# A change to a kernel

A Trainium2 kernel in raw Bass. Each change is traced through the code before it is run; then its result is given, and at the end why.

## The inputs

From the reference program:

~~~python
kernel_name = 'mk_prb_d1_jaxref_r8_8cc22e'
~~~

The reference program's inputs, by name, type and shape:

~~~text
L0_attn_x: float32 [32, 256, 128]
L0_attn_Wq: float32 [128, 128]
L0_attn_Wk: float32 [128, 128]
L0_attn_Wv: float32 [128, 256]
L0_attn_Wg: float32 [128, 256]
L0_attn_Wgk: float32 [128, 4]
L0_attn_bgk: float32 [4]
L0_attn_Wo: float32 [256, 128]
L0_attn_gnorm_w: float32 [64]
L0_ffn_gate_w: float32 [128, 8]
L0_ffn_w1: float32 [8, 128, 512]
L0_ffn_b1: float32 [8, 512]
L0_ffn_w2: float32 [8, 512, 128]
L0_ffn_b2: float32 [8, 128]
~~~

## The kernel

This version passes the check below. Parts that the changes do not touch are left out, as marked.

~~~python
from contextlib import ExitStack
import concourse.bass as bass
from concourse import mybir
ALU = mybir.AluOpType
ACT = mybir.ActivationFunctionType
AX = mybir.AxisListType
F32 = mybir.dt.float32
BF16 = mybir.dt.bfloat16
I32 = mybir.dt.int32
F32R = mybir.dt.float32r
P = 128
LN_EPS = 1e-5
# ... lines 13 to 16 left out
def inside(i, j, d, n):
    return not isinstance(i, int) or 0 <= i * 2 + j + d < n
class Chain:
    def __init__(self, eng, sem, per_step):
        self.eng, self.sem, self.per_step = eng, sem, per_step
# ... lines 22 to 30 left out
def build_layer(nc, x, Wq, Wk, Wv, Wg, Wgk, bgk, Wo, gnorm_w, gate_w, w1, b1, w2, b2, out):
    SEQS, SEQ, D = x.shape
    TOKENS = SEQS * SEQ
    TILES = TOKENS // P
    H = Wgk.shape[1]
    DK = Wq.shape[1] // H
    DV = Wv.shape[1] // H
    HV = H * DV
    EXP, _, FF = w1.shape
    FC = FF // P
    NL = EXP + H
    assert D == P and H * DK == P and SEQ == 2 * P and HV == 2 * P and FF == 4 * P
    GT = 4
    GROUPS = TILES // GT
    SUPER = GROUPS // 4
# ... lines 46 to 48 left out
    LS = P // GT
# ... lines 50 to 60 left out
    KC = TE // P
# ... lines 62 to 68 left out
    with ExitStack() as ctx:
# ... lines 70 to 73 left out
        def sem(name):
            return ctx.enter_context(nc.semaphore(name))
# ... lines 76 to 81 left out
        before = sb("before", [P, P], BF16)
# ... lines 83 to 94 left out
        wq_sb = sb("wq_sb", [P, H * DK])
        wk_sb = sb("wk_sb", [P, H * DK])
        wvg_sb = sb("wvg_sb", [P, 2 * HV])
        w_hi = sb("w_hi", [P, 2 * H * DK + 2 * HV], F32R)
        w_lo = sb("w_lo", [P, 2 * H * DK + 2 * HV], F32R)
        wr_sb = sb("wr_sb", [P, NL])
        wr_pad = sb("wr_pad", [P, GT, P + LS])
# ... lines 102 to 107 left out
        xT_all = sb("xT_all", [P, SEQS, SEQ])
        w2_sb = xT_all[:, 0:EXP * FC * D // SEQ, :].rearrange("p s n -> p (s n)").rearrange("p (e c d) -> p e c d", c=FC, d=D)
# ... lines 110 to 127 left out
        e_k = sb("e_k", [P, TILES, H])
# ... lines 129 to 132 left out
        onehot = sb("onehot", [P, TILES, EXP], BF16)
        count = sb("count", [P, KC], BF16)
# ... lines 135 to 146 left out
        x_hi = [sb(f"x_hi{j}", [P, SEQ], F32R) for j in range(2)]
        x_lo = [sb(f"x_lo{j}", [P, SEQ], F32R) for j in range(2)]
        gcB = [sb(f"gcB{j}", [P, 2 * H, P]) for j in range(2)]
        E = [sb(f"E{j}", [P, 2, H * P]) for j in range(2)]
        qb = sb("qb", [P, 2, SEQ])
        eqB = [sb(f"eqB{j}", [P, P]) for j in range(2)]
        qe = [sb(f"qe{j}", [P, P]) for j in range(2)]
        kT = sb("kT", [P, SEQ])
# ... lines 155 to 157 left out
        kd = sb("kd", [P, H * DK])
# ... lines 159 to 176 left out
        psQK = ps("psQK", [P, 512])
# ... lines 178 to 183 left out
        x_loaded = [sem(f"x_loaded{g}") for g in range(GROUPS)]
# ... lines 185 to 190 left out
        eqB_loaded = [sem(f"eqB_loaded{j}") for j in range(2)]
# ... lines 192 to 199 left out
        xT_copied = sem("xT_copied")
# ... lines 201 to 210 left out
        dve_route = sem("dve_route")
        act_decay = sem("act_decay")
        pe_decay = sem("pe_decay")
        ex_ready = sem("ex_ready")
        count_ready = sem("count_ready")
        total_ready = sem("total_ready")
        slot_ready = sem("slot_ready")
        slot_read = sem("slot_read")
        blank_made = sem("blank_made")
        first_consts = sem("first_consts")
        band_step = sem("band_step")
        first_band = sem("first_band")
        band_made = sem("band_made")
        dve_late = sem("dve_late")
        wo_scaled = sem("wo_scaled")
        sort_cleared = sem("sort_cleared")
        placed = sem("placed")
        w_split = sem("w_split")
        hi_ready = sem("hi_ready")
        lo_ready = sem("lo_ready")
        qk_ready = sem("qk_ready")
        vg_ready = sem("vg_ready")
        a_ready = sem("a_ready")
# ... lines 234 to 239 stand in the diff
        qk_copied = sem("qk_copied")
        v_copied = sem("v_copied")
        th_ready = sem("th_ready")
        sq_ready = sem("sq_ready")
        e_ready = sem("e_ready")
        oT_copied = sem("oT_copied")
        dve_ms = sem("dve_ms")
        p_ready = sem("p_ready")
        kd_ready = sem("kd_ready")
        og_ready = sem("og_ready")
        dve_on = sem("dve_on")
        s_copied = sem("s_copied")
        gate_ready = sem("gate_ready")
        res_ready = sem("res_ready")
        e_masked = sem("e_masked")
        rms_ready = sem("rms_ready")
        tick = sem("tick")
        sidx_ready = sem("sidx_ready")
        xgn_ready = sem("xgn_ready")
        xgT_ps_ready = sem("xgT_ps_ready")
        xgT_copied = sem("xgT_copied")
        w_copied = sem("w_copied")
        h_ready = sem("h_ready")
        gelu_done = sem("gelu_done")
        y_ready = sem("y_ready")
        dve_y = sem("dve_y")
        STATS_N = 2 * UT + 1
        DECAY_N = 6
        W_LOADS = 1 + EXP * (1 + FC)
        MS_N, Y_N = 2, 2
        LAST = SEQS - 1
        block = ctx.enter_context(nc.Block())
        @block.sync
# ... lines 273 to 286 stand in the diff
                sp.dma_start(cleared[:, k:k + 1, :, :].rearrange("p a n c -> p (a n) c"), blank[:]).then_inc(sort_cleared, 16)
            gc_rows = gc_dram.rearrange("(a p) t -> p a t", p=P)
            eq_rows = eq_dram.rearrange("(a p) t -> p a t", p=P)
            def store_decays(a):
                sp.wait_ge(act_decay, a * DECAY_N + 4)
                sp.dma_start(gc_rows[:, a, :], gcT[:, a, :]).then_inc(gc_stored[a], 16)
                sp.wait_ge(act_decay, a * DECAY_N + 5)
                sp.dma_start(eq_rows[:, a, :], eqT[:, a, :]).then_inc(eq_stored[a], 16)
            store_decays(0)
            sp.wait_ge(gc_stored[0], 16)
            def load_gc(i, j):
                s = i * 2 + j
                sp.dma_start(gcB[j][:].rearrange("p h t -> p (h t)"),
                             gc_dram[bass.ds(s * 2 * H, 2 * H), :].rearrange("r t -> (r t)").partition_broadcast(P)).then_inc(gcB_loaded[j], 16)
            def load_eq(i, j):
                s = i * 2 + j
                sp.dma_start(eqB[j][:], eq_dram[bass.ds((s * 2 + 1) * H, H), :].unsqueeze(1).to_broadcast([H, DK, P])).then_inc(eqB_loaded[j], 16)
            def store_res(i, j):
# ... lines 305 to 315 stand in the diff
                    sp.wait_ge(qe_ready, s + 1)
                    load_eq(i + 1, j)
                if inside(i, j, -3, SEQS):
                    store_res(*turn(i, j, -3, 2))
                if inside(i, j, 2, SEQS):
                    sp.wait_ge(e_ready, s + 1)
                    load_gc(i + 1, j)
            sp.wait_ge(blank_made, 2)
            step(0, 0)
            clear(0)
            clear(1)
            step(0, 1)
            store_decays(1)
            clear(2)
            clear(3)
            step(1, 0)
            sp.dma_start(w1b[:, :, FF + FC:WB], b2.partition_broadcast(P)).then_inc(w_loaded, 16)
            step(1, 1)
            sp.wait_ge(gc_stored[1], 16)
# ... lines 335 to 347 left out
            sp.wait_ge(hi_ready, EXP * FC * D // SEQ)
            sp.wait_ge(lo_ready, EXP * FC * D // SEQ)
# ... lines 350 to 358 left out
            def load_block(i, j):
                b = i * R + j
                if not (isinstance(i, int) and i == 0):
# ... lines 362 to 378 left out
        def _(pool):
# ... lines 380 to 396 left out
            nc.gpsimd.memset(blank[:, :, D + 1:D + 2], float(TOKENS)).then_inc(blank_made, 1)
# ... lines 398 to 417 left out
            for h in range(H):
                pool.wait_ge(pool_consts, c[0])
                const(nc.gpsimd.memset(headmask[h * DK:(h + 1) * DK, h * DV:(h + 1) * DV], 1.0))
                const(nc.gpsimd.memset(qmask[h * DK:(h + 1) * DK, h % 2:h % 2 + 1], float(DK) ** -0.5))
# ... lines 422 to 484 left out
        def _(pe):
            def transpose_x(g):
                pe.wait_ge(x_loaded[g], 16)
                if g >= 2:
                    pe.wait_ge(xT_copied, g - 1)
                for k in range(GT):
                    last = nc.tensor.transpose(psA[:, g % 2, k * P:(k + 1) * P], x_all[:, g * GT + k, 0:D], ident[:])
                last.then_inc(xt_ps_ready, 1)
# ... lines 493 to 495 left out
            def centre_w():
                pe.wait_ge(proj_loaded, 4 * 16)
                nc.tensor.matmul(psQK[:, 0:P], centre[:], wq_sb[:], start=True, stop=True)
                nc.tensor.matmul(psQK[:, P:2 * P], centre[:], wk_sb[:], start=True, stop=True)
# ... lines 500 to 502 left out
            def logits(g):
                S, q = divmod(g, GT)
                pe.wait_ge(xT_copied, g + 1)
                if g == 0:
                    pe.wait_ge(wr_padded, 1)
                if q == 0 and S >= 2:
                    pe.wait_ge(lgT_copied, S)
                last = nc.tensor.matmul(ps_lgT[S][:], wr_flat[:, q * P:(q + 1) * P], xT_flat[:, g * GT * P:(g + 1) * GT * P],
                                        start=(q == 0), stop=(q == GT - 1))
                if q == GT - 1:
                    last.then_inc(lgT_ps_ready, 1)
            def logits_back(S):
                pe.wait_ge(lgT_copied, S + 1)
                if S >= 1:
                    pe.wait_ge(lg_copied, S)
                if S == 2:
                    pe.wait_ge(act_decay, 5)
                    pe.wait_ge(dve_route, ROUTE["gdiff0"])
                    pe.wait_ge(b1_copied, 1)
                for k in range(GT):
                    last = nc.tensor.transpose(ps_lg[S][:, k * P:(k + 1) * P], lgT[S % 2][:, k * P:(k + 1) * P], ident[:])
                last.then_inc(lg_ps_ready, 1)
            def decay_sums(a):
                pe.wait_ge(dve_route, ROUTE[f"g{a}"])
                pe.wait_ge(act_decay, a * DECAY_N + 3)
# ... lines 528 to 538 left out
            oh = onehot[:].rearrange("p t e -> p (t e)")
            def count_tokens():
                pe.wait_ge(dve_route, ROUTE["onehot"])
                for a in range(KC):
                    last = nc.tensor.matmul(psT[:, 2 * P + a:2 * P + a + 1], oh[:, a * P:(a + 1) * P], onesb[:, 0:1], start=True, stop=True)
                last.then_inc(count_ready, 1)
            def count_totals():
                pe.wait_ge(dve_route, ROUTE["count"])
                pe.wait_ge(band_made, 1)
                for a in range(KC):
                    last = nc.tensor.matmul(psT[:, 2 * P:2 * P + EXP], count_bc[:, a, :], band[:, BAND - EXP:BAND], start=(a == 0), stop=(a == KC - 1))
                last.then_inc(total_ready, 1)
            def slots(n):
                at = slice(n * TE // 2, (n + 1) * TE // 2)
                pe.wait_ge(dve_route, ROUTE["count"])
                nc.tensor.matmul(psT[:, 2 * P:4 * P], before[:], oh[:, at], start=True, stop=False)
                for a in range(KC):
                    b = (KC - 1 - a) * P + n * TE // 2
                    last = nc.tensor.matmul(psT[:, 2 * P:4 * P], count_bc[:, a, :], band[:, b:b + TE // 2], start=False, stop=(a == KC - 1))
                last.then_inc(slot_ready, 1)
            def proj_qk(i, j):
                s = i * 2 + j
                pe.wait_ge(hi_ready, s + 1)
                pe.wait_ge(lo_ready, s + 1)
# ... lines 563 to 569 stand in the diff
                last.then_inc(qk_ready, 1)
            def proj_vg(i, j):
                s = i * 2 + j
                parts = [(x_hi[j], w_hi), (x_hi[j], w_lo), (x_lo[j], w_hi)]
                if not (isinstance(i, int) and s == 0):
                    pe.wait_ge(v_copied, s)
                    pe.wait_ge(th_ready, s)
                    pe.wait_ge(gate_ready, s)
                for k in range(2):
                    for n, (xp, wp) in enumerate(parts):
                        last = nc.tensor.matmul(psVG[:, k, :], xp[:, k * P:(k + 1) * P], wp[:, 2 * P:], start=(n == 0), stop=(n == 2))
                last.then_inc(vg_ready, 1)
            def scores(i, j):
                s = i * 2 + j
                pe.wait_ge(qk_copied, s + 1)
                nc.tensor.transpose(psKS[:, 0:P], kT[:, 0:P], ident[:]).then_inc(k0_ready, 1)
                if not (isinstance(i, int) and s == 0):
                    pe.wait_ge(p_ready, s * 2)
                for k in range(2):
                    for r in range(2):
                        rows_r = slice(r * 2 * DK, (r + 1) * 2 * DK)
                        last = nc.tensor.matmul(psA[:, r, k * SEQ:(k + 1) * SEQ].rearrange("p (b t) -> p b t", b=2), kT[rows_r, k * P:(k + 1) * P], qb[rows_r, :, k * P:(k + 1) * P],
# ... lines 592 to 599 left out
            def own_half(i, j, k):
# ... lines 601 to 603 left out
                for h in range(H):
                    last = nc.tensor.matmul(psO[:, k * HV + h * DV:k * HV + (h + 1) * DV], pr[:, h // 2, k * SEQ + h % 2 * P:k * SEQ + (h % 2 + 1) * P],
# ... lines 606 to 608 left out
            def outputs(i, j):
                s = i * 2 + j
                if not (isinstance(i, int) and s == 0):
# ... lines 612 to 614 left out
                pe.wait_ge(qe_ready, s + 1)
                nc.tensor.matmul(psO[:, HV:2 * HV], qe[j][:], S_sb[:], start=False, stop=False, skip_group_check=True)
                own_half(i, j, 1).then_inc(o_ready, 1)
            def transpose_on(i, j):
                s = i * 2 + j
                pe.wait_ge(dve_on, (s + 1))
                if not (isinstance(i, int) and s == 0):
# ... lines 622 to 631 left out
                        last = nc.tensor.matmul(psT[:, k * D:(k + 1) * D], oT[:, 2 * k + a, :], wo_sb[:, a, :],
                                                start=(a == 0), stop=(a == 1))
                last.then_inc(wo_ready, 1)
            def step(i, j, extra=None):
                if inside(i, j, 0, SEQS):
                    scores(i, j)
                if inside(i, j, 1, SEQS):
                    proj_qk(*turn(i, j, 1, 2))
                    proj_vg(*turn(i, j, 1, 2))
                if inside(i, j, 0, SEQS):
                    state(i, j)
                if inside(i, j, -2, SEQS):
                    project_out(*turn(i, j, -2, 2))
                if extra:
                    extra()
                if inside(i, j, 0, SEQS):
                    outputs(i, j)
                if inside(i, j, -1, SEQS):
                    transpose_on(*turn(i, j, -1, 2))
# ... lines 651 to 657 stand in the diff
            pe.wait_ge(first_consts, 6)
            centre_wr()
            transpose_x(2)
            logits(0)
            transpose_x(3)
            logits(1)
            logits(2)
            transpose_x(4)
            logits(3)
            centre_w()
            for g in range(4, 7):
                transpose_x(g + 1)
                logits(g)
            logits(7)
            logits_back(0)
            transpose_x(8)
# ... lines 674 to 705 stand in the diff
            proj_qk(1, 0)
            proj_vg(1, 0)
            decay_sums(1)
            state(0, 1)
            outputs(0, 1)
            pe.wait_ge(act_decay, DECAY_N + 5)
            pe.wait_ge(dve_route, ROUTE["gdiff1"])
            transpose_on(0, 0)
            pe.wait_ge(wo_scaled, 2)
            step(1, 0, extra=count_tokens)
            step(1, 1, extra=count_totals)
            step(2, 0, extra=lambda: slots(0))
            step(2, 1, extra=lambda: slots(1))
            with pe.Fori(3, SEQS // 2 - 1) as i:
                for j in range(2):
                    step(i, j)
            last = SEQS // 2 - 1
            step(last, 0)
            psXT = [psQK, psKS]
            psY = [psA[:, 0, :], psA[:, 1, :]]
            def transpose_rows(i, j):
                b = i * R + j
                pe.wait_ge(xgn_ready, b + 1)
                if not (isinstance(i, int) and b < 2):
                    pe.wait_ge(xgT_copied, b - 1)
                nc.tensor.transpose(psXT[j % 2][:, 0:P], xgn[j % 4][:], ident[:]).then_inc(xgT_ps_ready, 1)
            def layer1(i, j):
# ... lines 733 to 735 left out
                if not (isinstance(i, int) and b < 2):
# ... lines 737 to 741 left out
            def layer2(i, j, e):
                b = i * R + j
                pe.wait_ge(gelu_done, b + 1)
                if isinstance(i, int) and b < 2:
# ... lines 746 to 755 left out
            def block_step(i, j, back=True):
# ... lines 757 to 759 left out
                if not (isinstance(i, int) and i * R + j + 1 >= BLOCKS):
# ... lines 761 to 766 left out
            pe.wait_ge(qe_ready, SEQS)
# ... lines 768 to 791 left out
        def _(act):
# ... lines 793 to 801 left out
            def copy_xT(g):
                act.wait_ge(xt_ps_ready, g + 1)
                nc.scalar.copy(xT_flat[:, g * GT * P:(g + 1) * GT * P], psA[:, g % 2, :]).then_inc(xT_copied, 1)
            def pad_wr():
                act.wait_ge(wr_centred, 1)
                act.wait_ge(first_consts, 6)
                for q in range(GT):
                    last = nc.scalar.copy(wr_pad[:, q, 0:NL], psVG[:, 1, 0:NL])
                last.then_inc(wr_padded, 1)
            def w_high():
                act.wait_ge(w_centred, 1)
                nc.scalar.copy(w_hi[:, 0:2 * P], psQK[:, 0:2 * P]).then_inc(w_hi_ready, 1)
# ... lines 814 to 816 left out
            def copy_lgT(S):
                act.wait_ge(lgT_ps_ready, S + 1)
                if S >= 2:
                    act.wait_ge(lg_ps_ready, S - 1)
                nc.scalar.copy(lgT[S % 2], ps_lgT[S][:]).then_inc(lgT_copied, 1)
            def copy_lg(S):
                act.wait_ge(lg_ps_ready, S + 1)
                n = GT * GT
                nc.scalar.copy(lg[:, S * n:(S + 1) * n, :].rearrange("p (g k) n -> p g k n", k=GT),
                               psT[:].rearrange("p (k g n) -> p g k n", g=GT, n=LS)[:, :, :, 0:NL]).then_inc(lg_copied, 1)
            def log_gate(a):
                act.wait_ge(dve_route, ROUTE[f"az{a}"])
                nc.scalar.activation(ez[:], az[:], ACT.Exp, scale=-1.0).then_inc(act_decay, 1)
                act.wait_ge(act_decay, a * DECAY_N + 1)
                nc.scalar.activation(l1[:], ez[:], ACT.Ln, bias=one_col[:, 0:1]).then_inc(act_decay, 1)
                act.wait_ge(dve_stats, (a + 1) * STATS_N * TILES // UT // 2)
                nc.scalar.activation(lnv[:], vpe[:, a * HT:(a + 1) * HT].unsqueeze(2).to_broadcast([P, HT, H]), ACT.Ln).then_inc(act_decay, 1)
            def decay_rows(a):
                act.wait_ge(pe_decay, a + 1)
                nc.scalar.copy(gcT[:, a, :], psT[:, 0:P]).then_inc(act_decay, 1)
            def decay_exps(a):
                nc.scalar.activation(eqT[:, a, :], psT[:, 0:P], ACT.Exp).then_inc(act_decay, 1)
            def decay_keys(a):
                act.wait_ge(dve_route, ROUTE[f"gdiff{a}"])
                nc.scalar.activation(e_k[:, a * HT:(a + 1) * HT, :].rearrange("p t h -> p (t h)"), gdiff[:, a * HC:(a + 1) * HC], ACT.Exp).then_inc(act_decay, 1)
# ... lines 842 to 844 left out
            def soft_exps():
                act.wait_ge(dve_route, ROUTE["dr"])
                nc.scalar.activation(ex[:], d_all[:], ACT.Exp).then_inc(ex_ready, 1)
            ngcf = ngc[:].rearrange("p t h -> p (t h)")
            def copy_qk(i, j):
                s = i * 2 + j
                act.wait_ge(qk_ready, s + 1)
                if not (isinstance(i, int) and s == 0):
                    act.wait_ge(k0_ready, s)
                    act.wait_ge(a_ready, s * 2)
                for b in range(2):
                    nc.scalar.activation(qb[:, b, :], psQK[:, 0:SEQ], ACT.Identity, scale=qmask[:, b:b + 1])
                nc.scalar.copy(kT[:], psQK[:, SEQ:2 * SEQ]).then_inc(qk_copied, 1)
            def tanh(i, j):
                s = i * 2 + j
                act.wait_ge(vg_ready, s + 1)
                if not (isinstance(i, int) and s == 0):
# ... lines 862 to 866 left out
            def copy_v(i, j):
                s = i * 2 + j
                act.wait_ge(vg_ready, s + 1)
                if not (isinstance(i, int) and s < 2):
                    act.wait_ge(o_ready, s - 1)
                nc.scalar.copy(v_sb[j][:], psVG[:, :, 0:HV]).then_inc(v_copied, 1)
            def exp_dec(i, j):
                s = i * 2 + j
                act.wait_ge(gcB_loaded[j], (i + 1) * 16)
                if not (isinstance(i, int) and s < 2):
# ... lines 877 to 882 left out
            def square(i, j):
                s = i * 2 + j
                act.wait_ge(o_ready, s + 1)
                if not (isinstance(i, int) and s == 0):
                    act.wait_ge(dve_ms, (s - 1) * MS_N + 1)
                nc.scalar.activation(sq[:].rearrange("p k n -> p (k n)"), psO[:], ACT.Square).then_inc(sq_ready, 1)
            def copy_oT(i, j):
                s = i * 2 + j
                act.wait_ge(oT_ps_ready, s + 1)
                if not (isinstance(i, int) and s == 0):
                    act.wait_ge(wo_ready, s)
                nc.scalar.copy(oT[:].rearrange("p a t -> p (a t)"), psT[:]).then_inc(oT_copied, 1)
            def split_hi(i, j):
                s = i * 2 + j
                nc.scalar.copy(x_hi[j][:], xT_all[:, bass.ds(s, 1), :].rearrange("p a n -> p (a n)")).then_inc(hi_ready, 1)
            def step(i, j):
                if inside(i, j, 1, SEQS):
                    split_hi(*turn(i, j, 1, 2))
                if inside(i, j, 0, SEQS):
                    exp_dec(i, j)
                if inside(i, j, -1, SEQS):
                    square(*turn(i, j, -1, 2))
                if inside(i, j, -2, SEQS):
                    copy_oT(*turn(i, j, -2, 2))
                if inside(i, j, 1, SEQS):
                    copy_qk(*turn(i, j, 1, 2))
                    tanh(*turn(i, j, 1, 2))
                    copy_v(*turn(i, j, 1, 2))
# ... lines 911 to 955 stand in the diff
            copy_v(1, 0)
            decay_rows(1)
            decay_exps(1)
            decay_keys(1)
            step(1, 0)
            step(1, 1)
            soft_exps()
            with act.Fori(2, SEQS // 2 - 1) as i:
                for j in range(2):
                    step(i, j)
            last = SEQS // 2 - 1
            for j in range(2):
                step(last, j)
            psXT = [psQK, psKS]
            def copy_rows(i, j):
                b = i * R + j
                act.wait_ge(xgT_ps_ready, b + 1)
                if not (isinstance(i, int) and b < 2):
                    act.wait_ge(h_ready, b - 1)
                nc.scalar.copy(xgT[j % 2][:], psXT[j % 2][:, 0:P]).then_inc(xgT_copied, 1)
            def gelu(i, j):
                b = i * R + j
                act.wait_ge(h_ready, b + 1)
                if not (isinstance(i, int) and b < 2):
                    act.wait_ge(y_ready, b - 1)
                if isinstance(i, int) and b < 2:
# ... lines 982 to 986 left out
            def block_step(i, j):
                if not (isinstance(i, int) and i * R + j + 1 >= BLOCKS):
# ... lines 989 to 1009 left out
        def _(dve):
            c_stats = Chain(dve, dve_stats, STATS_N)
            def statistics(u):
                c_stats.begin(u)
                for g in range(u * UT // GT, (u + 1) * UT // GT):
                    dve.wait_ge(x_loaded[g], 16)
                    for k in range(GT):
                        t = g * GT + k
                        c_stats.up(nc.vector.bn_stats(stats[u % 2][:, t % UT, :], x_all[:, t, 0:D]))
                c_stats.wait()
                dve.sem_inc(tick, 1)
                for k in range(UT):
                    c_stats.up(nc.vector.bn_aggr(mv[:, u * UT + k, :], stats[u % 2][:, k, :]))
                c_stats.wait()
                c_stats.up(nc.vector.tensor_scalar(vpe[:, u * UT:(u + 1) * UT], mv[:, u * UT:(u + 1) * UT, 1], LN_EPS, None, ALU.add))
                c_stats.end()
            def split_lo(i, j):
                s = i * 2 + j
                dve.wait_ge(hi_ready, s + 1)
                nc.vector.tensor_tensor(x_lo[j][:], xT_all[:, bass.ds(s, 1), :].rearrange("p a n -> p (a n)"), x_hi[j][:].bitcast(F32), ALU.subtract).then_inc(lo_ready, 1)
            c = Chain(dve, dve_route, 0)
            c.begin(0)
            def then(ins, name=None):
                c.up(ins)
                if name:
                    assert ROUTE[name] == c.n, (name, c.n)
# ... lines 1036 to 1040 left out
            def w_low():
                dve.wait_ge(w_hi_ready, 1)
                nc.vector.tensor_tensor(w_lo[:, 0:2 * P], psQK[:, 0:2 * P], w_hi[:, 0:2 * P].bitcast(F32), ALU.subtract).then_inc(w_split, 1)
                dve.wait_ge(w_hi_ready, 3)
                nc.vector.tensor_tensor(w_lo[:, 2 * P:2 * P + HV], psVG[:, 0, 0:HV], w_hi[:, 2 * P:2 * P + HV].bitcast(F32), ALU.subtract).then_inc(w_split, 1)
                nc.vector.scalar_tensor_tensor(w_lo[:, 2 * P + HV:], psVG[:, 0, HV:2 * HV], 0.5, w_hi[:, 2 * P + HV:].bitcast(F32), ALU.mult, ALU.subtract).then_inc(w_split, 1)
            def decay_logits(a):
                half = slice(a * HT, (a + 1) * HT)
                dve.wait_ge(lg_copied, 2 * a + 2)
                dve.wait_ge(rstd_ready, (a + 1) * TILES // UT // 2)
                then(nc.vector.tensor_tensor(z[:], lg[:, half, EXP:NL], bc(rstd[:, half].unsqueeze(2), [P, HT, H]), ALU.mult))
                then(nc.vector.tensor_tensor(z[:], z[:], bc(bgk_bc[:].unsqueeze(1), [P, HT, H]), ALU.add))
                then(nc.vector.scalar_tensor_tensor(az[:], zf, -1.0, zf, ALU.mult, ALU.max), f"az{a}")
            def decay_gates(a):
                dve.wait_ge(act_decay, a * DECAY_N + 2)
                then(nc.vector.scalar_tensor_tensor(g_half[:], zf, 0.0, l1[:], ALU.min, ALU.subtract), f"g{a}")
            def decay_terms(a):
                n = ngc[:, a * HT:(a + 1) * HT, :].rearrange("p t h -> p (t h)")
                dve.wait_ge(pe_decay, a + 1)
                dve.wait_ge(act_decay, a * DECAY_N + 5)
                dve.wait_ge(b1_copied, 1)
                then(nc.vector.scalar_tensor_tensor(n, psT[:, P:P + HC], -1.0, lnvf, ALU.mult, ALU.subtract))
                then(nc.vector.tensor_tensor(gdiff[:, a * HC:(a + 1) * HC], psT[:, 2 * P:2 * P + HC], n, ALU.add), f"gdiff{a}")
            def router_logits(a):
                t = a * HT
                m, d, l = lmax[:, t:t + HT], d_all[:, t:t + HT, :], lg[:, t:t + HT, 0:EXP]
                then(nc.vector.tensor_reduce(m, l, AX.X, ALU.max))
                then(nc.vector.tensor_tensor(d, l, bc(m.unsqueeze(2), [P, HT, EXP]), ALU.subtract))
            def choose(a):
                t = a * HT
                v, m = val[:, t:t + HT, :], vmax[:, t:t + HT]
                then(nc.vector.scalar_tensor_tensor(v, d_all[:, t:t + HT, :], 0.0, bc(rev[:].unsqueeze(1), [P, HT, EXP]), ALU.is_equal, ALU.mult))
                then(nc.vector.tensor_reduce(m, v, AX.X, ALU.max))
                then(nc.vector.tensor_tensor(onehot[:, t:t + HT, :], v, bc(m.unsqueeze(2), [P, HT, EXP]), ALU.is_equal), "onehot" if a else None)
            def scale_logits():
                dve.wait_ge(rstd_ready, TILES // UT)
                then(nc.vector.tensor_tensor(d_all[:], d_all[:], bc(rstd[:].unsqueeze(2), [P, TILES, EXP]), ALU.mult), "dr")
            def make_band():
                nc.vector.tensor_scalar(band_i[:], band_i[:], EXP - 1, None, ALU.bitwise_and).then_inc(band_step, 1)
                dve.wait_ge(band_step, 1)
                nc.vector.tensor_scalar(band[:], band_i[:], 0, None, ALU.is_equal).then_inc(first_band, 1)
            def read_counts():
                dve.wait_ge(count_ready, 1)
                then(nc.vector.tensor_copy(count[:], psT[:, 2 * P:2 * P + KC]))
            def spread_counts():
                then(nc.vector.tensor_copy(count_bc[:], bc(count[:].unsqueeze(2), [P, KC, P])), "count")
            def read_totals():
                dve.wait_ge(total_ready, 1)
                then(nc.vector.tensor_scalar(tot_i[:], psT[:, 2 * P:2 * P + EXP], float(P - 1), None, ALU.add))
            def block_starts():
# ... lines 1091 to 1096 left out
                then(nc.vector.tensor_scalar(base[:], cb[a][:, EXP - 1:2 * EXP - 1], float(P), None, ALU.mult))
# ... lines 1098 to 1103 left out
            def positions():
                dve.wait_ge(slot_read, 2)
                then(nc.vector.tensor_tensor(slot_f[:], slot_f[:], onehot[:], ALU.mult))
                then(nc.vector.tensor_reduce(pos[:], slot_f[:], AX.X, ALU.add), "all")
# ... lines 1108 to 1113 left out
            def row_terms():
                late(nc.vector.tensor_copy(x_all[:, :, D + 1], ids[:]))
                late(nc.vector.scalar_tensor_tensor(x_all[:, :, D + 3], mv[:, :, 0], -1.0, rstd[:], ALU.mult, ALU.mult))
# ... lines 1117 to 1120 left out
                late(nc.vector.tensor_copy(pos_i[:], pos[:]))
            def scale_wo():
                dve.wait_ge(small_loaded, SMALL * 16)
                for a in range(2):
                    nc.vector.tensor_scalar(wo_sb[:, a, :], wo_raw[:, a, :], gn_col[:, 0:1], float(DV) ** 0.5, ALU.mult, ALU.mult).then_inc(wo_scaled, 1)
            def block_experts():
                late(nc.vector.tensor_copy(iota_f[:], iota_i[:]))
                late(nc.vector.tensor_tensor(isge[:], bc(iota_f[:, 0:BLOCKS].unsqueeze(2), [P, BLOCKS, EXP - 1]),
                                             bc(upto_e[:, 0:EXP - 1].unsqueeze(1), [P, BLOCKS, EXP - 1]), ALU.is_ge))
                late(nc.vector.tensor_reduce(be_f[:], isge[:], AX.X, ALU.add))
                late(nc.vector.tensor_copy(be[:], be_f[:]))
            c_ms = Chain(dve, dve_ms, MS_N)
            def mean_square(i, j):
                s = i * 2 + j
                c_ms.begin(s)
                dve.wait_ge(sq_ready, s + 1)
                c_ms.up(nc.vector.tensor_reduce(ms[:], sq[:].rearrange("p k (h d) -> p (k h) d", d=DV), AX.X, ALU.add))
                c_ms.wait()
                if not (isinstance(i, int) and s == 0):
                    dve.wait_ge(rms_ready, s)
# ... lines 1141 to 1146 stand in the diff
                dve.wait_ge(qk_copied, s + 1)
                if not (isinstance(i, int) and s < 2):
                    dve.wait_ge(o_ready, s - 1)
                nc.vector.scalar_tensor_tensor(qe[j][:], psQK[:, P:SEQ], float(DK) ** -0.5, eqB[j][:], ALU.mult, ALU.mult).then_inc(qe_ready, 1)
            def probs(i, j):
                s = i * 2 + j
                dve.wait_ge(e_masked, s + 1)
                if not (isinstance(i, int) and s == 0):
                    dve.wait_ge(o_ready, s)
                for r in range(2):
                    dve.wait_ge(a_ready, s * 2 + r + 1)
                    nc.vector.tensor_tensor(pr[:, r, :].rearrange("p (k n) -> p k n", k=2), psA[:, r, :].rearrange("p (k n) -> p k n", k=2),
                                            E[j][:, :, r * SEQ:(r + 1) * SEQ], ALU.mult).then_inc(p_ready, 1)
            def decay_k(i, j):
                s = i * 2 + j
                dve.wait_ge(k0_ready, s + 1)
                nc.vector.tensor_tensor(kd[:].rearrange("p (h d) -> p h d", d=DK), psKS[:, 0:P].rearrange("p (h d) -> p h d", d=DK),
                                        bc(e_k[:, bass.ds(s * 2, 1), :].rearrange("p a h -> p (a h)").unsqueeze(2), [P, H, DK]), ALU.mult).then_inc(kd_ready, 1)
            def gated(i, j):
                s = i * 2 + j
                dve.wait_ge(sq_ready, s + 1)
                nc.vector.tensor_tensor(og[:].rearrange("p k n -> p (k n)"), psO[:], gate[j][:].rearrange("p k n -> p (k n)"), ALU.mult).then_inc(og_ready, 1)
            def normed(i, j):
# ... lines 1170 to 1172 left out
                if not (isinstance(i, int) and s == 0):
                    dve.wait_ge(oT_ps_ready, s)
                nc.vector.tensor_tensor(on[:].rearrange("p k (h d) -> p (k h) d", d=DV), og[:].rearrange("p k (h d) -> p (k h) d", d=DV),
                                        bc(rms[:].unsqueeze(2), [P, 2 * H, DV]), ALU.mult).then_inc(dve_on, 1)
            def copy_state(i, j):
                s = i * 2 + j
                dve.wait_ge(s_ready, s + 1)
                if not (isinstance(i, int) and s == 0):
                    dve.wait_ge(o_ready, s)
                nc.vector.tensor_tensor(S_sb[:], psKS[:, HV:2 * HV], headmask[:], ALU.mult).then_inc(s_copied, 1)
            def make_gate(i, j):
# ... lines 1184 to 1186 left out
                nc.vector.scalar_tensor_tensor(gate[j][:], th[:], 1.0, psVG[:, :, HV:2 * HV], ALU.add, ALU.mult).then_inc(gate_ready, 1)
            def residual(i, j):
                s = i * 2 + j
                dve.wait_ge(wo_ready, s + 1)
                if not (isinstance(i, int) and s < 2):
# ... lines 1192 to 1194 left out
            def step(i, j, aside=None, read=None):
# ... lines 1196 to 1198 left out
                if inside(i, j, 1, SEQS):
                    split_lo(*turn(i, j, 1, 2))
                if aside:
                    aside()
                if inside(i, j, -1, SEQS):
                    mean_square(*turn(i, j, -1, 2))
                if inside(i, j, 0, SEQS):
                    decay_k(i, j)
                    probs(i, j)
                if inside(i, j, -1, SEQS):
                    gated(*turn(i, j, -1, 2))
                if inside(i, j, 0, SEQS):
                    copy_state(i, j)
                if inside(i, j, -1, SEQS):
                    normed(*turn(i, j, -1, 2))
                if inside(i, j, 1, SEQS):
                    scale_q(*turn(i, j, 1, 2))
                if read:
                    read()
                if inside(i, j, -2, SEQS):
                    residual(*turn(i, j, -2, 2))
            for u in range(4):
# ... lines 1221 to 1262 stand in the diff
            step(2, 0, aside=block_starts, read=lambda: read_slots(0))
            step(2, 1, aside=row_terms, read=lambda: read_slots(1))
            step(3, 0, aside=positions)
            step(3, 1, aside=sort_data)
            step(4, 0, aside=block_experts)
            step(4, 1)
            c_late.end()
            with dve.Fori(5, SEQS // 2 - 1) as i:
                for j in range(2):
                    step(i, j)
            last = SEQS // 2 - 1
            step(last, 0)
            c_y = Chain(dve, dve_y, Y_N)
            psY = [psA[:, 0, :], psA[:, 1, :]]
            def expert_of(i, j):
                return dve.value_load(be[0:1, bass.ds(i * R + j, 1)], min_val=0, max_val=EXP - 1)
            def copy_w(i, j, e):
                b = i * R + j
                if isinstance(i, int) and b < 4:
# ... lines 1282 to 1285 left out
            def norm_rows(i, j):
                b = i * R + j
                dve.wait_ge(xg_loaded[j], (i + 1) * 16)
                if not (isinstance(i, int) and b < 4):
                    dve.wait_ge(xgT_ps_ready, b - 3)
                nc.vector.tensor_scalar(xgn[j % 4][:], xg[j][:, 0:D], xg[j][:, D + 2:D + 3], xg[j][:, D + 3:D + 4], ALU.mult, ALU.add).then_inc(xgn_ready, 1)
            def weigh(i, j):
                b = i * R + j
                c_y.begin(b)
                if not (isinstance(i, int) and i == 0):
# ... lines 1296 to 1300 left out
                c_y.up(nc.vector.tensor_scalar(yw[j][:], yb[j % 2][:], xg[j][:, D:D + 1], None, ALU.mult))
                c_y.end()
            def block_step(i, j, e):
                if not (isinstance(i, int) and i * R + j + 3 >= BLOCKS):
                    copy_w(*turn(i, j, 3, R), e)
                if not (isinstance(i, int) and i * R + j + 3 >= BLOCKS):
                    norm_rows(*turn(i, j, 3, R))
                if j + 1 < R and not (isinstance(i, int) and i * R + j + 4 >= BLOCKS):
# ... lines 1309 to 1327 left out
            mean_square(last, 1)
            gated(last, 1)
            residual(last, 0)
            copy_w(0, 3, e)
            norm_rows(0, 3)
            normed(last, 1)
            e = expert_of(0, 4)
            weigh(0, 0)
            residual(last, 1)
            for j in range(1, R):
                e = block_step(0, j, e)
            with dve.Fori(1, TURNS - 1) as i:
                e = expert_of(*turn(i, 0, 3, R))
                for j in range(R):
                    e = block_step(i, j, e)
            e = expert_of(TURNS - 1, 3)
            for j in range(TAIL):
                e = block_step(TURNS - 1, j, e)
POOL_CONSTS = 24
# ... lines 1347 to 1353 stand in the diff
    import numpy as _np
    import concourse.bacc as _bacc
    from concourse import mybir as _mybir
    from concourse.bass_utils import run_bass_kernel_spmd as _run
    nc = _bacc.Bacc("TRN2", target_bir_lowering=False, num_devices=1)
    arrays, args = {}, []
    for name in _INS:
        a = _np.ascontiguousarray(inputs[name])
        arrays[f"in_{name}_dram"] = a
        args.append(nc.dram_tensor(f"in_{name}_dram", a.shape, _mybir.dt.from_np(a.dtype), kind="ExternalInput").ap())
    shape = inputs["L0_attn_x"].shape
    args.append(nc.dram_tensor("out_0_dram", shape, _mybir.dt.float32, kind="ExternalOutput").ap())
    build_layer(nc, *args)
    r = _run(nc, [arrays], core_ids=[0])
    return r.results[0]["out_0_dram"]
~~~

## The check

Each version is built for the chip and then run in the instruction-level simulator with its race detector on. The run must end, and the outputs must be finite and agree with the reference within bounds. A version can fail by a data race, a semaphore race, a deadlock, NaN or inf, wrong values, a read of memory that it has not written, or a refusal by the build. The simulator fills memory that was never written with NaN and refuses most reads of bytes that still belong to an earlier tile.

## Change 1, to the kernel above

~~~diff
--- before.py
+++ after.py
@@ -234,6 +234,7 @@
         k0_ready = sem("k0_ready")
         s_ready = sem("s_ready")
         o_ready = sem("o_ready")
+        q0_taken = sem("q0_taken")
         qe_ready = sem("qe_ready")
         oT_ps_ready = sem("oT_ps_ready")
         wo_ready = sem("wo_ready")
@@ -273,14 +274,14 @@
         def _(sp):
             def load_x(g):
                 sp.dma_start(x_all[:, g * GT:(g + 1) * GT, 0:D], x_t[:, g * GT:(g + 1) * GT, :]).then_inc(x_loaded[g], 16)
-            for g in range(GROUPS // 2):
+            for g in range(GROUPS - GT):
                 load_x(g)
             sp.dma_start(bgk_bc[:], bgk.partition_broadcast(P)).then_inc(small_loaded, 16)
             for a in range(2):
                 sp.dma_start(gn_col[a * DV:(a + 1) * DV, :], gnorm_w.rearrange("(d a) -> d a", a=1)).then_inc(small_loaded, 16)
             sp.dma_start(b1_rows[:], b1.rearrange("e (c f) -> (e c) f", f=P)).then_inc(small_loaded, 16)
             sp.dma_start(wo_raw[:], Wo.rearrange("(a p) d -> p a d", p=P)).then_inc(small_loaded, 16)
-            for g in range(GROUPS // 2, GROUPS):
+            for g in range(GROUPS - GT, GROUPS):
                 load_x(g)
             cleared = sorted_dram.rearrange("(p a n) c -> p a n c", p=P, n=BR)
             def clear(k):
@@ -305,11 +306,11 @@
                 s = i * 2 + j
                 sp.wait_ge(res_ready, s + 1)
                 sp.dma_start(out_t[:, bass.ds(s * 2, 2), :], res[j][:]).then_inc(res_stored[j], 16)
-            for j in range(2):
-                load_gc(0, j)
+            load_gc(0, 0)
             sp.wait_ge(eq_stored[0], 16)
-            for j in range(2):
-                load_eq(0, j)
+            load_eq(0, 0)
+            load_gc(0, 1)
+            load_eq(0, 1)
             def step(i, j):
                 s = i * 2 + j
                 if inside(i, j, 2, SEQS):
@@ -563,7 +564,10 @@
                 parts = [(x_hi[j], w_hi), (x_hi[j], w_lo), (x_lo[j], w_hi)]
                 if not (isinstance(i, int) and s == 0):
                     pe.wait_ge(qk_copied, s)
-                    pe.wait_ge(qe_ready, s)
+                    if isinstance(i, int) and s == 1:
+                        pe.wait_ge(q0_taken, 1)
+                    else:
+                        pe.wait_ge(qe_ready, s)
                 for a in range(2):
                     for n, (xp, wp) in enumerate(parts):
                         last = nc.tensor.matmul(psQK[:, a * SEQ:(a + 1) * SEQ], wp[:, a * P:(a + 1) * P], xp[:], start=(n == 0), stop=(n == 2))
@@ -651,7 +655,7 @@
             xT_flat = xT_all[:].rearrange("p s n -> p (s n)")
             wr_flat = wr_pad[:].rearrange("p a n -> p (a n)")
             pe.wait_ge(first_consts, 3)
-            for a in range(6):
+            for a in range(8):
                 nc.tensor.matmul(psT[:, 0:P], ident[:], ident[:], start=True, stop=True)
             transpose_x(0)
             transpose_x(1)
@@ -674,32 +678,33 @@
             transpose_x(9)
             logits_back(1)
             transpose_x(10)
+            logits(8)
             transpose_x(11)
-            logits(8)
+            logits(9)
             pe.wait_ge(w_split, 3)
             proj_qk(0, 0)
-            logits(9)
             proj_vg(0, 0)
             transpose_x(12)
-            transpose_x(13)
             pe.wait_ge(pool_consts, POOL_CONSTS)
             transpose_b1()
             decay_sums(0)
             logits(10)
+            transpose_x(13)
             logits(11)
             transpose_x(14)
             transpose_x(15)
+            logits(12)
+            logits(13)
+            logits_back(2)
+            logits(14)
+            logits(15)
             pe.wait_ge(lgT_copied, 2)
             pe.wait_ge(xT_copied, GROUPS)
             scores(0, 0)
-            logits(12)
-            logits_back(2)
             proj_qk(0, 1)
+            logits_back(3)
             proj_vg(0, 1)
-            for g in range(13, 16):
-                logits(g)
             state(0, 0)
-            logits_back(3)
             pe.wait_ge(lgT_copied, 4)
             outputs(0, 0)
             scores(0, 1)
@@ -911,45 +916,46 @@
             copy_xT(0)
             copy_xT(1)
             pad_wr()
-            for g in range(2, 5):
-                copy_xT(g)
+            copy_xT(2)
+            act.wait_ge(xT_copied, 1)
+            split_hi(0, 0)
+            copy_xT(3)
+            copy_xT(4)
             copy_lgT(0)
             w_high()
+            split_hi(0, 1)
             for g in range(5, 8):
                 copy_xT(g)
             copy_lgT(1)
             copy_lg(0)
             copy_xT(8)
+            copy_lg(1)
             copy_xT(9)
-            copy_lg(1)
-            act.wait_ge(xT_copied, 1)
-            split_hi(0, 0)
             copy_xT(10)
+            log_gate(0)
             copy_xT(11)
-            log_gate(0)
             copy_qk(0, 0)
             copy_xT(12)
-            copy_xT(13)
             decay_rows(0)
             decay_exps(0)
             copy_b1()
+            copy_xT(13)
             copy_lgT(2)
             copy_xT(14)
             copy_xT(15)
             tanh(0, 0)
             copy_v(0, 0)
             decay_keys(0)
-            split_hi(0, 1)
+            copy_lg(2)
+            copy_lgT(3)
             exp_dec(0, 0)
-            copy_lg(2)
             copy_qk(0, 1)
+            copy_lg(3)
+            log_gate(1)
             tanh(0, 1)
             copy_v(0, 1)
-            copy_lgT(3)
-            copy_lg(3)
             split_hi(1, 0)
             exp_dec(0, 1)
-            log_gate(1)
             square(0, 0)
             copy_qk(1, 0)
             tanh(1, 0)
@@ -1141,6 +1147,13 @@
                 c_ms.up(nc.vector.scalar_tensor_tensor(msn[:].rearrange("p (k h) -> p k h", h=H), ms[:].rearrange("p (k h) -> p k h", h=H), DV * RMS_EPS,
                                                        bc(vpe[:, bass.ds(s * 2, 2)].unsqueeze(2), [P, 2, H]), ALU.add, ALU.mult))
                 c_ms.end()
+            def take_q0():
+                dve.wait_ge(qk_copied, 1)
+                nc.vector.tensor_scalar(qe[0][:], psQK[:, P:SEQ], float(DK) ** -0.5, None, ALU.mult).then_inc(q0_taken, 1)
+            def scale_q0():
+                dve.wait_ge(eqB_loaded[0], 16)
+                dve.wait_ge(q0_taken, 1)
+                nc.vector.tensor_tensor(qe[0][:], qe[0][:], eqB[0][:], ALU.mult).then_inc(qe_ready, 1)
             def scale_q(i, j):
                 s = i * 2 + j
                 dve.wait_ge(eqB_loaded[j], (i + 1) * 16)
@@ -1221,42 +1234,42 @@
                 statistics(u)
             w_low()
             split_lo(0, 0)
+            statistics(4)
+            statistics(5)
             dve.wait_ge(small_loaded, SMALL * 16)
             decay_logits(0)
-            statistics(4)
+            statistics(6)
             decay_gates(0)
-            statistics(5)
+            statistics(7)
+            take_q0()
+            split_lo(0, 1)
+            router_logits(0)
             decay_terms(0)
-            statistics(6)
-            statistics(7)
             dve.wait_ge(pool_consts, POOL_CONSTS)
             then(nc.vector.tensor_copy(rev[:], rev_i[:]))
-            split_lo(0, 1)
-            scale_q(0, 0)
+            choose(0)
             make_gate(0, 0)
-            dve.wait_ge(act_decay, DECAY_N)
             decay_k(0, 0)
-            router_logits(0)
+            make_band()
+            scale_q0()
+            decay_logits(1)
             probs(0, 0)
-            scale_wo()
+            router_logits(1)
             copy_state(0, 0)
             scale_q(0, 1)
-            decay_logits(1)
+            decay_gates(1)
             make_gate(0, 1)
             split_lo(1, 0)
-            choose(0)
+            choose(1)
+            scale_wo()
             mean_square(0, 0)
             decay_k(0, 1)
-            decay_gates(1)
             probs(0, 1)
             gated(0, 0)
             copy_state(0, 1)
             normed(0, 0)
             scale_q(1, 0)
             decay_terms(1)
-            make_band()
-            router_logits(1)
-            choose(1)
             step(1, 0, aside=scale_logits, read=read_counts)
             step(1, 1, aside=spread_counts, read=read_totals)
             dve.wait_ge(act_decay, 2 * DECAY_N)
@@ -1347,7 +1360,7 @@
 LATE = 5
 SMALL = 5
 PLACE_FROM = 7
-ROUTE = {"az0": 3, "g0": 4, "gdiff0": 6, "az1": 12, "onehot": 23, "g1": 16, "gdiff1": 18, "dr": 24, "count": 26, "all": 35}
+ROUTE = {"az0": 3, "g0": 4, "gdiff0": 8, "az1": 15, "onehot": 21, "g1": 18, "gdiff1": 23, "dr": 24, "count": 26, "all": 35}
 _INS = ["L0_attn_x", "L0_attn_Wq", "L0_attn_Wk", "L0_attn_Wv", "L0_attn_Wg", "L0_attn_Wgk", "L0_attn_bgk", "L0_attn_Wo",
         "L0_attn_gnorm_w", "L0_ffn_gate_w", "L0_ffn_w1", "L0_ffn_b1", "L0_ffn_w2", "L0_ffn_b2"]
 def kernel(**inputs):
~~~

### Trace

1. Hunks in order.
- New semaphore `q0_taken`.
- SP: 12 x loads now precede the small loads, and 4 follow them. Touches `x_loaded[g]` and `small_loaded`.
- SP: the first loads now run gc0, eq0, gc1, eq1. Touches `gcB`, `eqB` and their semaphores.
- PE `proj_qk`: s == 1 waits `q0_taken` instead of `qe_ready`. Touches psQK.
- PE: 8 warm-up matmuls on psT instead of 6.
- PE: logits, x transposes, `logits_back` and the first projections are reordered. Touches psA, psT, psQK and `ps_lgT`.
- ACT: `split_hi`, `copy_lg`, `copy_lgT`, `log_gate` and `copy_xT` are reordered.
- DVE: `take_q0` and `scale_q0` added, which split the first `scale_q` in two. Touches qe[0].
- DVE: the prologue is reordered, and `dve.wait_ge(act_decay, DECAY_N)` disappears.
- `ROUTE` gets new numbers.

2. ROUTE numbers, counted through the DVE order:
- `decay_logits(0)` 3 (az0), `decay_gates(0)` 4 (g0).
- `router_logits(0)` 6, `decay_terms(0)` 8 (gdiff0).
- The rev copy 9, `choose(0)` 12, `decay_logits(1)` 15 (az1).
- `router_logits(1)` 17, `decay_gates(1)` 18 (g1).
- `choose(1)` 21 (onehot), `decay_terms(1)` 23 (gdiff1).
- `scale_logits` 24 (dr), then counts 25 and 26.

All agree with the table, so the asserts hold.

3. SP hunks. Does a consumer need a load that now comes later? Every group has its own `x_loaded[g]`, and DVE waits `small_loaded` at `SMALL * 16`. `load_gc(0, 1)` now follows `sp.wait_ge(eq_stored[0], 16)`, which is fed by act_decay 5 on ACT. ACT's `exp_dec(0, 0)` comes after `decay_exps(0)`. Nothing circles.

4. `q0_taken`. Does `proj_qk(0, 1)` overwrite psQK too early? It waits `qk_copied` 1 (ACT's reads) and `q0_taken` 1 (the DVE read in `take_q0`). `take_q0` itself waits `qk_copied` 1, so ACT and DVE do not read that bank together. The operands are one PSUM input and an SBUF output, legal on VectorE. `scale_q0` waits `q0_taken` before re-reading qe[0], and `eqB_loaded[0]` 16. `qe_ready` still gets one increment for s = 0. This part is closed.

5. `ps_lgT`, whose definition is left out. Can logits 12 to 15 before `scores(0, 0)` disturb a bank? `logits(12)` waits `lgT_copied` 3, and `outputs(0, 0)` still follows `pe.wait_ge(lgT_copied, 4)`. In the old order these logits straddled scores, proj_qk, proj_vg and state. That points to psO for S = 2 and 3, which has no user until `outputs`. The definition is unseen, so this stays an inference; no fault is shown.

6. psT. `logits_back(2)` waits act_decay 5, gdiff0 = 8 and `b1_copied`. DVE reaches 8 after `take_q0` (`qk_copied` 1), `split_lo(0, 1)` (`hi_ready` 2) and `decay_terms(0)` (`pe_decay` 1, act_decay 5). PE supplies these from `proj_qk(0, 0)` and `decay_sums(0)`, both before `logits_back(2)`. `logits_back(3)` waits `lg_copied` 3, which is ACT `copy_lg(2)`.

7. Deadlock by the later waits.
- DVE `decay_logits(1)` needs `lg_copied` 4, so ACT must pass `exp_dec(0, 0)` and `copy_qk(0, 1)`.
- `copy_qk(0, 1)` needs `qk_ready` 2, `k0_ready` 1 and `a_ready` 2, all issued by PE before `logits_back(3)`.
- PE's `proj_vg(0, 1)` needs `gate_ready` 1 and `th_ready` 1; `make_gate(0, 0)` precedes `decay_logits(1)`.
- ACT's `log_gate(1)` needs az1 = 15, which needs only the above.

No cycle appears in the printed lines.

8. `split_hi(0, 0)` and `split_hi(0, 1)` read tokens 0 to 511, exactly the output of `copy_xT(0)`. `act.wait_ge(xT_copied, 1)` covers both. `split_hi(1, 0)` reads group 1; by then `lgT_ps_ready` 1 has been awaited, and behind it PE waited `xT_copied` 4.

9. The removed wait. `dve.wait_ge(act_decay, DECAY_N)` demanded act_decay 6. The increments for a = 0 are three in `log_gate(0)`, 4 in `decay_rows(0)`, 5 in `decay_exps(0)` and 6 in `decay_keys(0)`. The sixth marks the write of `e_k[:, 0:HT, :]`. `decay_k(0, 0)` reads `e_k[:, bass.ds(s * 2, 1), :]`, tile 0 of that write, and its only printed wait is `dve.wait_ge(k0_ready, s + 1)`. Does another wait now stand in for the lost one?

10. DVE waits before `decay_k(0, 0)`:
- `decay_terms(0)` takes act_decay only to 5, one short of the key exponentials.
- `take_q0` takes `qk_copied` 1, and `split_lo(0, 1)` takes `hi_ready` 2. Both come earlier on ACT.
- `make_gate(0, 0)` has its waits left out. It needs `th` and psVG; ACT runs `tanh(0, 0)`, `copy_v(0, 0)`, then `decay_keys(0)`, so either completion precedes the write.
- The first printed DVE wait beyond 6 is in `decay_gates(1)`, act_decay 8, after `decay_k(0, 0)`.

11. Does PE carry the order through `k0_ready` 1? `scores(0, 0)` waits `qk_copied` 1, `lgT_copied` 2 and `xT_copied` 16. Before it, `logits_back(2)` waits `lgT_copied` 3, `lg_copied` 2, act_decay 5, dve_route 8 and `b1_copied`. On ACT the order is `copy_lgT(2)`, `copy_xT(14)`, `copy_xT(15)`, `tanh(0, 0)`, `copy_v(0, 0)`, `decay_keys(0)`, `copy_lg(2)`, `copy_lgT(3)`. Every value PE awaited is produced before `decay_keys(0)`; `lg_copied` 3 is awaited only in `logits_back(3)`, after `scores(0, 0)`. So no chain runs from the ACT write to the DVE read.

12. Gdiff0 releases both `decay_keys(0)` on ACT and `logits_back(2)` on PE, and both branches go on separately to the e_k bytes. The Trainium skill's big-picture page says that engines run in parallel and synchronise only through semaphores, so a usual lead of ACT is not an order. `decay_k(0, 1)` is safe, since it follows the act_decay 8 wait.

13. Moved `make_band` follows the `POOL_CONSTS` wait, and `choose(0)` follows the rev copy. `choose(1)` still precedes `scale_logits`, so the zero test sees unscaled d_all. These close.

14. Weighing: the order table, psQK handling and liveness hold as printed. The lost act_decay 6 wait leaves an SBUF write by ScalarE and a read by VectorE on `e_k` unordered on every schedule. If the read came first it would meet unwritten bytes, but the delay through PE makes that less likely than the detector's report. The only escape would be a wait for a later ACT event in the omitted lines of `make_gate`. The forecast is a data race on `e_k`.

Verdict before the run: it fails with a data race (chance of passing: 10 in 100).

### Result

The version failed with a data race.

~~~text
RaceCondition: Single-core race (core 0)
READ(e_k) without proper synchronization with prior op WRITE(e_k) which is Activation instruction #50, but this READ is only synchronized with Activation instructions through #49.
Prior Instruction I-3529 : ACT Activation wait:S[dve_route]>=8 out=[dt.float32@e_k_set:[[256, 128], [1, 128]]] in=[dt.float32@gdiff_set:[[256, 128], [1, 128]], 0, 1, 0] func=ActivationFunctionType.Exp  update:S[act_decay]++1
Current Instruction I-4429 : DVE TensorTensor wait:S[k0_ready]>=1 out=[dt.float32@kd_set:[[128, 128], [1, 128]]] in=[dt.float32@psKS_set:[[512, 128], [1, 128]], dt.float32@e_k_set:[[256, 128], [1, 4], [0, 32]]] op=AluOpType.mult  update:S[kd_ready]++1
~~~

## Trying a fix

Step 9 found it, and 10 to 12 rule out substitutes. Activation #50 is `decay_keys(0)`, released by gdiff0 = 8 and raising act_decay to 6; DVE's `decay_k(0, 0)` is ordered only through #49. The deleted `act_decay` wait must return directly before that read.

~~~diff
--- before.py
+++ after.py
@@ -1250,4 +1250,5 @@
             choose(0)
             make_gate(0, 0)
+            dve.wait_ge(act_decay, DECAY_N)
             decay_k(0, 0)
             make_band()
~~~

`act_decay` reaches 6 only when the key exponentials complete, so the read is ordered. ACT needs gdiff0 and work that PE issues before `scores(0, 0)`; DVE has already supplied gdiff0, so no cycle closes. The seventh increment needs az1 = 15, which DVE reaches after the wait, so the count is safe. `decay_k(0, 1)` already follows act_decay 8. The remaining risk is a second fault behind this one in the reordered PSUM work, whose bank assignments are partly left out. Chance of passing: 86 in 100.

The patched version passed the check.

The run confirms the restored wait, though not on a chip. It cures the fault: the read is ordered after the write it needs. The reordering stays; DVE gives up only reaching `decay_k(0, 0)` before `decay_keys(0)` ends. The same wait before `make_gate(0, 0)` would also order it, but hold that back too. "10 to 12 rule out substitutes" is too strong: step 10 left `make_gate` open, and the message excluded it.

## Why change 1 failed

The message and the Trainium skill's big-picture page give the rule: engines run in parallel and are ordered only through semaphores, so a read on another engine needs waits that lead back to the write's completion, through its own increment, through the completion of a later compute instruction or drain on the same engine, or through a third engine. The original kernel had such a wait in `dve.wait_ge(act_decay, DECAY_N)` before `decay_k(0, 0)`.

A chip could be harmed too: if DVE came first, `kd` would be built from whatever bytes `e_k` held before the write. No run on a chip was made.

The trace in hindsight. Steps 9 to 12 decided it. Step 5 is false in "these logits straddled scores, proj_qk, proj_vg and state": in the old order logits 12 to 15 all came after `scores(0, 0)` and before `state(0, 0)`, enclosing only `logits_back(2)`, `proj_qk(0, 1)` and `proj_vg(0, 1)`. Its psO placement was a guess, as it said. Step 6 is false in "PE supplies these": `qk_copied` 1, `hi_ready` 2 and `act_decay` 5 are incremented on ACT, by `copy_qk(0, 0)`, `split_hi(0, 1)` and `decay_exps(0)`. Step 7 is too strong in "needs only the above": `decay_logits(1)` also waits `rstd_ready`, and DVE passes the `POOL_CONSTS` wait and the `eqB_loaded[0]` wait of `scale_q0` before it. Steps 10 and 14 left the hidden waits of `make_gate` open; the result settles that nothing there, or elsewhere, ordered the read after the write. The pass of the patched version settles, for this check, the doubts on `ps_lgT` and liveness in steps 5 to 7.

To carry over. When a reorder deletes a semaphore wait, find the access that its count marked and test whether the remaining waits before the first conflicting access reach that count or the completion of a later compute instruction or drain on the same engine, directly or through a third engine. A wait for one less does not order that access by itself.
